# A change to a kernel

A Trainium2 kernel in Tile for eight cores. Each change is traced through the code before it is run; then its result is given, and at the end why.

## The inputs

From the reference program:

~~~python
kernel_name = 'mk_adaln_ffn_d1_seqx_r8_67c5cd'
~~~

The reference program's inputs, by name, type and shape, before any split over the cores:

~~~text
x: bfloat16 [64, 32, 512]
cond_512: bfloat16 [64, 64]
L0_cond_weights: bfloat16 [4, 32, 32, 3]
L0_cond_biases: bfloat16 [4, 32]
L0_cond_mod_w: bfloat16 [4, 32, 64]
L0_cond_mod_b: bfloat16 [4, 32]
L0_ffn_lora_A: bfloat16 [8, 16, 512]
L0_ffn_lora_B: bfloat16 [8, 512, 16]
L0_ffn_W: bfloat16 [512, 512]
L0_ffn_bias: bfloat16 [512]
L0_ffn_lora_weights: bfloat16 [8]
~~~

## The kernel

This version passes the check below.

~~~python
import numpy as np
import ml_dtypes
from concourse import mybir
from concourse.libnrt import (TRN2_NUM_CORES_PER_NODE, PhysicalAddress,
                              get_dma_mask_from_physical, logical_to_physical_core_id)
BF = mybir.dt.bfloat16
F32 = mybir.dt.float32
NODE = TRN2_NUM_CORES_PER_NODE
ALU = mybir.AluOpType
ACTF = mybir.ActivationFunctionType
EPS = 1e-8 * 288.0
BLUR = (0.125, 0.375, 0.375, 0.125)
def input_shard_spec():
    sh = ("core_a", "core_b", "hbm")
    return {"x": (sh, None, None), "cond_512": (sh, None)}
def bc(ap, axis, n):
    v = ap.unsqueeze(axis)
    shape = list(v.shape)
    shape[axis] = n
    return v.broadcast_to(shape)
def _consts():
    e32 = np.eye(32)
    ca = np.zeros((4, 32, 9, 32))
    for m in range(8):
        for k in range(3):
            if 0 <= m - k < 4:
                ca[k, :, m, :] = BLUR[m - k] * e32
    cu = np.zeros((4, 32, 5, 4, 32))
    for a in range(4):
        p, o = ((1, 0), (0, 1), (1, 1), (0, 2))[a]
        for i in range(3):
            for k in range(3):
                j = k - p - 1 + 2 * i
                if 0 <= j < 4:
                    cu[k, :, i + o, a, :] = 2 * BLUR[j] * e32
    sel = np.zeros((96, 3, 128))
    delta = np.zeros((96, 8))
    for s in range(8):
        for t in range(3):
            sel[t * 8 + s, 0, t] = 1
            sel[40 + t * 8 + s, 1, 125 + t] = 1
        sel[80 + s, 0, 3:] = 1
        sel[80 + s, 1, :125] = 1
        sel[80 + s, 2, :] = 1
    for r in range(88):
        delta[r, r % 8] = 1
    pat = np.zeros((128, 47))
    pat[:, 0:20] = 2.0
    pat[:, 0] = pat[:, 19] = 1.75
    pat[:, 22] = 2.0
    pat[:, 23:39] = 1.0
    pat[:, 41:47] = 1.0
    bfl = ml_dtypes.bfloat16
    early = ca.reshape(128, 288)[:96].astype(bfl)
    mid = np.concatenate([cu.reshape(128, 640), pat], 1)[:96].astype(bfl)
    late = np.concatenate([sel.reshape(96, 384), delta], 1).astype(bfl)
    return early, mid, late
def kernel(tc, ins, outs):
    nc = tc.nc
    x, style, out = ins["x"], ins["cond_512"], outs[0]
    cw, cbias = ins["L0_cond_weights"], ins["L0_cond_biases"]
    mw, mb = ins["L0_cond_mod_w"], ins["L0_cond_mod_b"]
    lA, lB = ins["L0_ffn_lora_A"], ins["L0_ffn_lora_B"]
    W, fbias, lw = ins["L0_ffn_W"], ins["L0_ffn_bias"], ins["L0_ffn_lora_weights"]
    np_early, np_mid, np_late = _consts()
    NE, NM, NL = np_early.shape[1], np_mid.shape[1], np_late.shape[1]
    d_early = nc.inline_tensor(np_early, name="k_early")
    d_mid = nc.inline_tensor(np_mid, name="k_mid")
    d_late = nc.inline_tensor(np_late, name="k_late")
    outr = out.rearrange("(b s) c l -> (s c) b l", s=4)
    V, SC, G, PE, SP = nc.vector, nc.scalar, nc.gpsimd, nc.tensor, nc.sync
    with tc.sbuf_pool(name="sb", bufs=1) as sb, tc.psum_pool(name="ps", bufs=1) as pp:
        ps = [pp.tile([128, 512], F32, name=f"ps{i}") for i in range(8)]
        def T(name, shape, dt=BF):
            return sb.tile(shape, dt, name=name)
        def flat(ap):
            return ap.rearrange("p a s -> p (a s)")
        wl = T("wl", [128, 32, 3])
        mwn = T("mwn", [128, 128])
        styn = T("styn", [128, 128])
        mwT = T("mwT", [65, 4, 4, 32])
        styT = T("styT", [65, 8])
        early = T("early", [96, NE])
        mid = T("mid", [96, NM])
        late = T("late", [96, NL])
        xed = T("xed", [32, 8, 14])
        xst = T("xst", [96, 8, 518])
        wn = T("wn", [128, 4, 512])
        an = T("an", [128, 512])
        bn = T("bn", [128, 8, 4, 16])
        lwc = T("lwc", [128, 1])
        bcol = T("bcol", [32, 4])
        xn = T("xn", [128, 2, 512])
        mine = T("mine", [128, 2, 512])
        identt = T("identt", [128, 128])
        onesq = T("onesq", [128, 128])
        ident = identt[:]
        i32 = identt[0:32, 0:32]
        ca = early[0:96, :]
        cu = mid[0:96, 0:640].rearrange("p (b m) -> p b m", b=5)
        pat1, pat2 = mid[0:32, 640:663], mid[0:32, 663:687]
        epsc = T("epsc", [128, 2], F32)
        r2 = T("r2", [128, 8, 32])
        r0 = T("r0", [128, 7, 32])
        r1 = T("r1", [128, 10, 32])
        xe = T("xe", [128, 16, 8])
        y0 = T("y0", [128, 16, 8])
        zt = T("zt", [128, 24, 8])
        wq = T("wq", [128, 2, 16, 8])
        lmask = T("lmask", [128, 2], F32)
        wt = T("wt", [96, 128])
        wtsq = T("wtsq", [96, 4, 4, 32])
        s32 = T("s32", [128, 4, 8], F32)
        s2 = T("s2", [128, 4, 8])
        sq = T("sq", [128, 4, 8], F32)
        d2 = T("d2", [128, 8], F32)
        g3 = T("g3", [128, 8], F32)
        g2 = T("g2", [128, 8], F32)
        g1 = T("g1", [128, 8], F32)
        sq10 = T("sq10", [128, 8], F32)
        E = T("E", [96, 2, 3, 4, 32])
        As = T("As", [128, 2, 4, 32])
        Ap = T("Ap", [128, 2, 2, 4, 32])
        Bp = T("Bp", [128, 2, 2, 4, 32])
        Dp = T("Dp", [128, 2, 2, 4, 32])
        fw = T("fw", [128, 480])
        fu = T("fu", [128, 288])
        bf32 = T("bf32", [32, 4], F32)
        bq = T("bq", [128, 4, 8])
        sb1 = T("sb1", [32, 8], F32)
        be1 = T("be1", [32, 23, 8], F32)
        bq2 = T("bq2", [128, 24, 8])
        b3p = T("b3p", [128, 12, 8])
        tmp2 = T("tmp2", [32, 23, 8], F32)
        S = T("S", [96, 8, 32])
        fb = T("fb", [128, 512])
        xnb = T("xnb", [128, 2, 512], F32)
        yc = T("yc", [128, 2, 4, 128], F32)
        lw2 = T("lw2", [128, 1], F32)
        FT = T("FT", [128, 4, 512])
        bo = T("bo", [128, 4, 128])
        bT = T("bT", [128, 512])
        q3c = T("q3c", [128, 2], F32)
        d3c = T("d3c", [128, 2], F32)
        yT = T("yT", [128, 2, 4, 128])
        wz = T("wz", [128, 128])
        pw, pq = ps[0], ps[1]
        ch = [ps[2], ps[3]]
        xr = x.rearrange("s c l -> c s l")
        Wr = W.rearrange("(b o) l -> o b l", o=128)
        def rr(t, b, n=4):
            return flat(t[:, b:b + n, :])
        def sc4(g, h, m):
            return bc(bc(g[:, 4 * h:4 * h + 4], 1, m), 3, 32)
        def msv(P, m):
            return P.rearrange("p (m s o) -> p m s o", m=m, s=4)
        def warm(n):
            for _ in range(n):
                PE.matmul(out=ps[7][:, 0:128], lhsT=wz[:], rhs=wz[:], start=True, stop=True)
        def ld_xst(h):
            for j in range(3):
                SP.dma_start(out=xst[32 * j:32 * j + 32, 4 * h:4 * h + 4, 4 - j:516 - j], in_=xr[:, 4 * h:4 * h + 4, :])
        def loads():
            V.memset(wz[:], 0.0)
            V.memset(styn[:], 0.0)
            V.memset(mwn[:, 64:128], 0.0)
            V.memset(onesq[:], 1.0)
            V.memset(epsc[:], EPS)
            V.memset(styT[:], 1.0)
            V.memset(xst[:, :, 0:4], 0.0)
            V.memset(xst[:, :, 514:518], 0.0)
            SP.dma_start(out=mwn[:, 0:64], in_=mw.rearrange("l c d -> (l c) d"))
            SP.dma_start(out=flat(wl[:]), in_=cw.rearrange("l o c k -> (l o) (c k)"))
            SP.dma_start(out=styn[0:8, 0:64], in_=style[:, :])
            SP.dma_start(out=mwT[64:65], in_=bc(mb[:, :].unsqueeze(0), 2, 4))
            SP.dma_start(out=early[:], in_=d_early[:, :])
            SP.dma_start(out=mid[:], in_=d_mid[:, :])
            SP.dma_start(out=bn[:].rearrange("p n q r -> p n (q r)"), in_=lB.rearrange("n (p q) r -> p n (q r)", q=4))
            SP.dma_start(out=wn[:, :, 0:256], in_=Wr[:, :, 0:256])
            SP.dma_start(out=lwc[:], in_=bc(lw[:], 1, 16), allow_slow_non_contiguous=True)
            SP.dma_start(out=an[:], in_=lA.rearrange("n r l -> (n r) l"))
            SP.dma_start(out=wn[:, :, 256:512], in_=Wr[:, :, 256:512])
            ld_xst(0)
            SP.dma_start(out=late[:], in_=d_late[:, :])
            ld_xst(1)
            SP.dma_start(out=fb[:], in_=fbias[:].partition_broadcast(128))
            for b in range(2):
                SP.dma_start(out=xn[:, b], in_=x[4 * b:4 * b + 4].rearrange("s c l -> (s c) l"))
        def early_consts():
            SC.activation(epsc[:, 1:2], epsc[:, 0:1], ACTF.Sqrt)
            G.affine_select(out=identt[:], in_=onesq[:], pattern=[[-1, 128]], compare_op=ALU.is_equal, fill=0.0,
                            base=0, channel_multiplier=1)
            V.memset(r2[:], 0.0)
            V.memset(r0[:], 0.0)
            V.memset(r1[:], 0.0)
            G.dma_start(out=bcol[:], in_=cbias.rearrange("l c -> c l"), allow_slow_non_contiguous=True)
            G.dma_start(out=xed[:, :, 0:7], in_=xr[:, :, 0:7], allow_slow_non_contiguous=True)
            G.dma_start(out=xed[:, :, 7:14], in_=xr[:, :, 505:512], allow_slow_non_contiguous=True)
            for t in (fw, fu, bq, bq2, b3p):
                V.memset(t[:], 0.0)
            V.memset(xe[:], 0.0)
            V.memset(y0[:], 0.0)
            V.memset(zt[:], 0.0)
            V.memset(wq[:], 0.0)
            V.memset(lmask[:, 0:1], 1.0)
            V.memset(lmask[0:3, 0:1], 0.0)
            V.memset(lmask[:, 1:2], 0.0)
            V.memset(lmask[0:125, 1:2], 1.0)
        def style_a():
            for i, P, eng in ((0, ps[1], V.tensor_copy), (1, ps[3], SC.copy)):
                PE.matmul(out=P[:, 0:64], lhsT=mwn[:], rhs=ident[:, 64 * i:64 * i + 64], start=True, stop=True)
                eng(mwT[0:64, 2 * i:2 * i + 2], bc(P[0:64, 0:64].rearrange("p (l c) -> p l c", l=2), 2, 4))
        def style_b():
            PE.matmul(out=ps[2][:, 0:8], lhsT=styn[:], rhs=ident[:, 0:8], start=True, stop=True)
            V.tensor_copy(styT[0:64, :], ps[2][0:64, 0:8])
        def wtrans():
            for k in range(3):
                PE.matmul(out=pw[32 * k:32 * k + 32, 0:128], lhsT=wl[:, :, k], rhs=ident, start=True, stop=True)
            V.tensor_copy(wt[:], pw[0:96, 0:128])
        def wsq():
            wv = bc(wt[:].rearrange("p (l c) -> p l c", l=4), 2, 4)
            V.tensor_tensor(wtsq[:], wv, wv, ALU.mult)
        def r2copy(lo, hi):
            for a in range(lo, hi):
                SC.copy(r2[32 * a:32 * a + 32, a:a + 3, :], wl[64:96].rearrange("p c k -> p k c"))
        def r0copy():
            for a in range(4):
                G.tensor_copy(r0[32 * a:32 * a + 32, a + 1:a + 4, :], wl[0:32].rearrange("p c k -> p k c"))
        def style_s():
            for l in range(4):
                PE.matmul(out=ps[6][:, 160 + 8 * l:168 + 8 * l], lhsT=mwT[:, l].rearrange("p r c -> p (r c)"), rhs=styT[:],
                          start=True, stop=True)
            SC.activation(flat(s2[:]), ps[6][:, 160:192], ACTF.Square)
            SC.copy(flat(s32[:]), ps[6][:, 160:192])
        def demod():
            for l in range(4):
                PE.matmul(out=pq[:, 192 + 8 * l:200 + 8 * l], lhsT=wtsq[:, l].rearrange("p r c -> p (r c)"),
                          rhs=s2[0:96, l, :], start=True, stop=True)
        def sqr():
            SC.activation(flat(sq[:]), pq[:, 192:224], ACTF.Sqrt, bias=epsc[:, 0:1])
        def g21():
            G.tensor_tensor(g2[:], s32[:, 2], s32[:, 1], ALU.mult)
        def sq10mul():
            G.tensor_tensor(sq10[:], sq[:, 1], sq[:, 0], ALU.mult)
        def amat():
            for m in range(2):
                PE.matmul(out=pw[:, 128 + 32 * m:160 + 32 * m], lhsT=ca[:, 128 * m:128 * m + 128],
                          rhs=wt[:, 96:128], start=True, stop=True)
        def r1mat():
            for b in range(5):
                PE.matmul(out=ps[5][:, 32 * b:32 * b + 32], lhsT=cu[:, b, :], rhs=wt[:, 32:64], start=True, stop=True)
        def r1c():
            SC.copy(r1[:, 2:7, :], ps[5][:, 0:160].rearrange("p (b o) -> p b o", b=5))
        def fwl():
            for k in range(3):
                PE.matmul(out=ps[4][0:32, 192 + 64 * k:256 + 64 * k], lhsT=wl[:, :, k],
                          rhs=ident.rearrange("p (l z) -> p l z", l=2)[:, :, 0:32], start=True, stop=True)
        def fwmat():
            for m in range(6):
                PE.matmul(out=ps[4][:, 32 * m:32 * m + 32], lhsT=ca[:, 32 * m:32 * m + 128], rhs=wt[:, 96:128],
                          start=True, stop=True)
        def fwc():
            SC.copy(fw[0:32, 0:384], ps[4][0:32, 0:384])
        def w02(l, k):
            c = 192 + 64 * k + 32 * (l == 2)
            return fw[:, c:c + 128]
        U = {(1, 0): 0, (1, 1): 32, (0, 0): 64, (1, 2): 96, (0, 1): 128, (0, 2): 160}
        def uf(p, i):
            return fu[:, U[p, i]:U[p, i] + 128]
        def fumat():
            c = 320
            for b in range(4):
                lo, hi = (32 if b == 3 else 0), (32 if b == 0 else 64)
                PE.matmul(out=ps[5][:, c:c + hi - lo], lhsT=rr(r1, b + 2), rhs=ident[:, lo:hi], start=True, stop=True)
                c += hi - lo
        def fuc():
            SC.copy(fu[0:32, 0:192], ps[5][0:32, 320:512])
        pa = pw[:, 128:192].rearrange("p (m o) -> p m o", m=2)
        def asmul(h):
            V.tensor_tensor(As[:], bc(pa, 2, 4), sc4(s32[:, 3], h, 2), ALU.mult)
        def apmul(h):
            if h == 0:
                V.tensor_tensor(Ap[:, 0], As[:], sc4(d2, 0, 2), ALU.mult)
            else:
                V.tensor_tensor(Ap[:, h], bc(pa, 2, 4), sc4(g3, h, 2), ALU.mult)
        def g3mul():
            V.tensor_tensor(g3[:], s32[:, 3], d2[:], ALU.mult)
        def d2r():
            V.reciprocal(d2[:], sq[:, 2])
        def g1r():
            V.reciprocal(g1[:], sq10[:])
        def d3r():
            V.reciprocal(d3c[:], q3c[:])
        def bmm(h):
            P, a0, a1 = ch[h], flat(Ap[:, h, 0]), flat(Ap[:, h, 1])
            PE.matmul(out=P[:, 0:128], lhsT=rr(r2, 0), rhs=a0, start=True, stop=True)
            PE.matmul(out=P[:, 128:256], lhsT=rr(r2, 4), rhs=a0, start=True, stop=False)
            PE.matmul(out=P[:, 128:256], lhsT=rr(r2, 0), rhs=a1, start=False, stop=True)
        def bmul(h):
            V.tensor_tensor(Bp[:, h], msv(ch[h][:, 0:256], 2), sc4(g2, h, 2), ALU.mult)
        def dmm(h):
            P, b0, b1 = ch[h], flat(Bp[:, h, 0]), flat(Bp[:, h, 1])
            PE.matmul(out=P[:, 0:128], lhsT=rr(r1, 2), rhs=b0, start=True, stop=False)
            PE.matmul(out=P[:, 0:128], lhsT=rr(r1, 0), rhs=b1, start=False, stop=True)
            PE.matmul(out=P[:, 128:256], lhsT=rr(r1, 6), rhs=b0, start=True, stop=False)
            PE.matmul(out=P[:, 128:256], lhsT=rr(r1, 4), rhs=b1, start=False, stop=True)
        def dmul(h):
            V.tensor_tensor(Dp[:, h], msv(ch[h][:, 0:256], 2), sc4(g1, h, 2), ALU.mult)
        def emm(h):
            P, d0, d1 = ch[h], flat(Dp[:, h, 0]), flat(Dp[:, h, 1])
            PE.matmul(out=P[0:96, 0:128], lhsT=rr(r0, 1, 3), rhs=d0, start=True, stop=True)
            PE.matmul(out=P[0:96, 128:256], lhsT=rr(r0, 4, 3), rhs=d0, start=True, stop=False)
            PE.matmul(out=P[0:96, 128:256], lhsT=rr(r0, 0, 3), rhs=d1, start=False, stop=True)
            PE.matmul(out=P[0:96, 256:384], lhsT=rr(r0, 3, 3), rhs=d1, start=True, stop=True)
        def emul(h):
            V.tensor_tensor(E[:, h], msv(ch[h][0:96, 0:384], 3), sc4(s32[0:96, 0], h, 3), ALU.mult)
        pe, psS = ps[5], ps[5]
        def xemul():
            V.tensor_tensor(xe[0:32, 1:15], xed[:].rearrange("p s q -> p q s"), bc(s32[0:32, 0], 1, 14), ALU.mult)
        def bias_a():
            G.tensor_copy(bf32[:], bcol[:])
        def bqm():
            G.tensor_tensor(bq[0:32], sq[0:32], bc(bf32[:], 2, 8), ALU.mult)
        def y015():
            G.tensor_tensor(y0[0:32, 15, :], bq[0:32, 0], g1[0:32], ALU.mult)
        def sb1m():
            G.tensor_tensor(sb1[:], s32[0:32, 2], bc(bf32[:, 1], 1, 8), ALU.mult)
        def be1m():
            G.tensor_tensor(be1[:], bc(sb1[:], 1, 23), bc(pat1, 2, 8), ALU.mult)
        def bq2m():
            G.tensor_tensor(bq2[0:32], bc(bq[0:32, 2], 1, 24), bc(pat2, 2, 8), ALU.mult)
        def b3pm():
            G.tensor_copy(b3p[0:32], bc(bq[0:32, 3], 1, 12))
        def d3col():
            for q in range(4):
                G.tensor_copy(q3c[32 * q:32 * q + 32], sq[32 * q:32 * q + 32, 3].rearrange("p (h s) -> p h s", h=2)[:, :, q])
        def edge0():
            o = pe[:, 0:96]
            PE.matmul(out=o, lhsT=ident, rhs=bc(bq[:, 0], 1, 12), start=True, stop=False)
            for k in range(3):
                PE.matmul(out=o.rearrange("p (w u s) -> p w u s", w=2, s=8), lhsT=w02(0, k),
                          rhs=xe[:].rearrange("p (w u) s -> p w u s", w=2)[:, :, k:k + 6, :], start=False, stop=(k == 2))
        def e0m():
            V.tensor_tensor(y0[0:32, 1:13], pe[0:32, 0:96].rearrange("p (u s) -> p u s", s=8), bc(g1[0:32], 1, 12), ALU.mult)
        pz = pe[:, 128:128 + 184].rearrange("p (z s) -> p z s", s=8)
        def edge1():
            pz5 = pe[:, 128:128 + 160].rearrange("p (w u q s) -> p w u q s", w=2, u=5, q=2)
            for p in range(2):
                for i in range(3):
                    rhs = y0[:, 0:14].rearrange("p (w u) s -> p w u s", w=2)[:, :, i:i + 5, :]
                    PE.matmul(out=pz5[:, :, :, p, :], lhsT=uf(p, i), rhs=rhs, start=(i == 0), stop=(i == 2))
            for i in range(3):
                PE.matmul(out=pz[:, 20:23], lhsT=uf(0, i), rhs=y0[:, 13:16], start=(i == 0), stop=(i == 2))
        def e1a():
            V.tensor_tensor(tmp2[:], pz[0:32], bc(g2[0:32], 1, 23), ALU.mult)
        def e1b():
            V.tensor_tensor(zt[0:32, 1:24], tmp2[:], be1[:], ALU.add)
        def edge2():
            o = pe[:, 320:512]
            PE.matmul(out=o, lhsT=ident, rhs=flat(bq2[:]), start=True, stop=False)
            for k in range(3):
                rhs = zt[:].rearrange("p (w u) s -> p w u s", w=2)[:, :, k:k + 8, :]
                PE.matmul(out=o[:, 0:128].rearrange("p (w u s) -> p w u s", w=2, s=8), lhsT=w02(2, k), rhs=rhs, start=False, stop=False)
            for k in range(3):
                PE.matmul(out=o[:, 144:192], lhsT=w02(2, k), rhs=bc(zt[:, 23], 1, 6), start=False, stop=(k == 2))
        def e2m():
            V.tensor_tensor(wq[0:32, :, 1:13].rearrange("p q h s -> p h q s"),
                            pe[0:32, 320:512].rearrange("p (h q s) -> p h q s", q=2, s=8),
                            bc(bc(g3[0:32], 1, 2), 1, 12), ALU.mult)
        def edge3():
            PE.matmul(out=psS[0:96, 0:32], lhsT=flat(b3p[:]), rhs=ident[:, 0:32], start=True, stop=False)
            for m in range(6):
                PE.matmul(out=psS[0:96, 0:32], lhsT=flat(wq[:, m % 2, m // 2:m // 2 + 12]), rhs=fw[:, 32 * m:32 * m + 32],
                          start=False, stop=(m == 5))
        def smul():
            V.tensor_tensor(S[:], bc(psS[0:96, 0:32], 1, 8), bc(late[:, 384:392], 2, 32), ALU.mult)
        def lora_a():
            G.tensor_scalar(lw2[:], lwc[:], 2.0, None, ALU.mult)
        def bom():
            V.tensor_copy(bo[:].rearrange("p q (n r) -> p q n r", n=8), bn[:].rearrange("p n q r -> p q n r"))
        def lora():
            for q in range(4):
                PE.matmul(out=ps[1][:].rearrange("p (o q) -> p o q", q=4)[:, :, q], lhsT=bo[:, q], rhs=ident, start=True, stop=True)
        def bTm():
            SC.activation(bT[:], ps[1][:], ACTF.Copy, scale=lw2[:, 0:1])
        FB = (6, 4, 0, 6)
        def ftr(lb):
            pf = ps[FB[lb]]
            for ob in range(4):
                PE.matmul(out=pf[:, 128 * ob:128 * ob + 128], lhsT=wn[:, ob, 128 * lb:128 * lb + 128], rhs=ident,
                          start=(ob == 0), stop=False, skip_group_check=True)
        def flora(lb):
            PE.matmul(out=ps[FB[lb]][:], lhsT=an[:, 128 * lb:128 * lb + 128], rhs=bT[:], start=False, stop=True, skip_group_check=True)
        def fevac(lb, eng=None):
            (eng or SC.copy)(FT[:, lb], ps[FB[lb]][:])
        CB = ((7, 2), (3, 7))
        LB = ((1, 2), (0, 3))
        def conv(h, j):
            P = ps[CB[h][j]]
            for i in range(2):
                lb = LB[j][i]
                for s in range(4):
                    o = P[:, 128 * i + 32 * s:128 * i + 32 * s + 32]
                    for g in range(3):
                        PE.matmul(out=o, lhsT=xst[:, 4 * h + s, 128 * lb + 3 * g:128 * lb + 3 * g + 128],
                                  rhs=E[:, h, g, s, :], start=(i == 0 and s == 0 and g == 0), stop=(g == 2),
                                  skip_group_check=True)
        def sedA():
            for i in range(2):
                PE.matmul(out=ps[1][:, 256 * i:256 * i + 256], lhsT=late[:, 128 * i:128 * i + 128], rhs=flat(S[:]),
                          start=True, stop=True)
        def sedB():
            PE.matmul(out=ps[5][:, 0:256], lhsT=late[:, 256:384], rhs=flat(S[:]), start=True, stop=True)
        def two(t, h, j):
            return t[:, h, 1:3] if j == 0 else t[:, h, 0:4:3]
        def ycopy(h, j):
            P = ps[CB[h][j]]
            src = P[:, 0:256].rearrange("p (b q) -> p b q", b=2)
            if j == 0:
                SC.copy(two(yc, h, 0), src)
            elif h == 0:
                V.tensor_tensor(two(yc, h, 1), src, bc(lmask[:], 2, 128), ALU.mult)
            else:
                for i in range(2):
                    SC.activation(yc[:, h, 3 * i], P[:, 128 * i:128 * i + 128], ACTF.Copy, scale=lmask[:, i:i + 1])
        def yevac(h, j):
            if j == 0:
                add = bc(ps[5][:, 128 * h:128 * h + 128], 1, 2)
            else:
                add = ps[1][:].rearrange("p (i q) -> p i q", i=2)[:, :, 128 * h:128 * h + 128]
            V.tensor_tensor(two(yT, h, j), two(yc, h, j), add, ALU.add)
        PB = ((4, 0), (6, 5))
        def ffn(h, c):
            for lb in (1, 2, 0, 3):
                PE.matmul(out=ps[PB[h][c]][:, 0:256], lhsT=yT[:, h, lb], rhs=FT[:, lb, 256 * c:256 * c + 256],
                          start=(lb == 1), stop=(lb == 3))
        def xnadd(h):
            G.tensor_tensor(xnb[:, h], xn[:, h], fb[:], ALU.add)
        def final(h, c):
            z = slice(256 * c, 256 * c + 256)
            V.scalar_tensor_tensor(mine[:, h, z], ps[PB[h][c]][:, 0:256], d3c[:, h:h + 1], xnb[:, h, z], ALU.mult, ALU.add)
        ET = mybir.EngineType
        with tc.manual_schedule(engines={ET.PE, ET.DVE, ET.Activation, ET.Pool, ET.SP}):
            loads()
            early_consts()
            warm(16)
            style_a()
            warm(2)
            wtrans()
            fwl()
            style_b()
            wsq()
            warm(4)
            style_s()
            r2copy(0, 2)
            bias_a()
            warm(4)
            amat()
            demod()
            sqr()
            asmul(0)
            warm(7)
            g21()
            r0copy()
            r2copy(2, 4)
            d2r()
            fwmat()
            apmul(0)
            r1mat()
            bqm()
            sq10mul()
            g3mul()
            r1c()
            bom()
            bq2m()
            bmm(0)
            apmul(1)
            fwc()
            lora()
            sb1m()
            bmul(0)
            fumat()
            d3col()
            bmm(1)
            xemul()
            fuc()
            ftr(0)
            g1r()
            dmm(0)
            lora_a()
            bmul(1)
            y015()
            edge0()
            bTm()
            be1m()
            d3r()
            ftr(1)
            e0m()
            dmm(1)
            dmul(0)
            b3pm()
            edge1()
            flora(1)
            e1a()
            flora(0)
            fevac(1)
            emm(0)
            e1b()
            ftr(2)
            emul(0)
            flora(2)
            fevac(0)
            edge2()
            dmul(1)
            fevac(2)
            conv(0, 0)
            e2m()
            edge3()
            conv(0, 1)
            ycopy(0, 0)
            smul()
            xnadd(0)
            emm(1)
            ycopy(0, 1)
            ftr(3)
            emul(1)
            flora(3)
            sedB()
            sedA()
            fevac(3)
            xnadd(1)
            yevac(0, 0)
            conv(1, 1)
            yevac(0, 1)
            ffn(0, 0)
            ycopy(1, 1)
            conv(1, 0)
            final(0, 0)
            yevac(1, 1)
            ffn(0, 1)
            ycopy(1, 0)
            yevac(1, 0)
            final(0, 1)
            ffn(1, 0)
            ffn(1, 1)
            final(1, 0)
            final(1, 1)
        recvS = [T(f"recvS{k}", [128, 3, 256]) for k in range(4)]
        recvX = [T(f"recvX{k}", [128, 4, 256]) for k in range(4)]
        allr = [r[:] for r in recvS + recvX]
        with tc.collective(replica_groups=[list(range(8))], shared_outs=allr, sems=8) as cc:
            for arm in tc.SwitchCoreId([mybir.EngineType.Pool], n=NODE):
                log = arm.logical
                rank = log % 8
                flag = arm.node_id_4 & 1
                root = PhysicalAddress.from_phys(logical_to_physical_core_id(log - rank, flag, trn_type="TRN2"))
                mask = get_dma_mask_from_physical(arm.pa.phys, root.phys)
                kw = dict(pid=root.pnc, routing_id=root.rid, dma_engine_mask=mask)
                if rank:
                    for k in range(4):
                        b, c = k // 2, k % 2
                        dst = recvS[k][:, rank - 1] if rank < 4 else recvX[k][:, rank - 4]
                        cc.remote_dma(dst, mine[:, b, 256 * c:256 * c + 256], remote_sem=cc.sems[k if rank < 4 else 4 + k], **kw)
                else:
                    cc.wait_entry_barrier(synchronizes=allr)
                    def total(lo, hi):
                        return sum(bin(get_dma_mask_from_physical(
                            logical_to_physical_core_id(log + r, flag, trn_type="TRN2"), root.phys)).count("1")
                            for r in range(lo, hi))
                    for k in range(4):
                        cc.wait_inc(cc.sems[k], total(1, 4), acquire=[recvS[k][:]])
                        cc.wait_inc(cc.sems[4 + k], total(4, 8), acquire=[recvX[k][:]])
        pid = SP.partition_id()
        with tc.If(pid == 0):
            def st_own(b, c):
                SP.dma_start(out=outr[:, b, 256 * c:256 * c + 256], in_=mine[:, b, 256 * c:256 * c + 256])
            def st_s(k):
                SP.dma_start(out=outr[:, k // 2 + 2:k // 2 + 8:2, 256 * (k % 2):256 * (k % 2) + 256], in_=recvS[k][:])
            def st_x(k):
                SP.dma_start(out=outr[:, k // 2 + 8:16:2, 256 * (k % 2):256 * (k % 2) + 256], in_=recvX[k][:])
            st_own(0, 0)
            st_s(0)
            st_own(0, 1)
            st_x(0)
            st_s(1)
            st_own(1, 0)
            st_x(1)
            st_s(2)
            st_own(1, 1)
            st_x(2)
            st_s(3)
            st_x(3)
~~~

## The check

Each version is built for the chip and then run in the instruction-level simulator with its race detector on. The run must end, and the outputs must be finite and agree with the reference within bounds. A version can fail by a data race, a semaphore race, a deadlock, NaN or inf, wrong values, a read of memory that it has not written, or a refusal by the build. The simulator fills memory that was never written with NaN and refuses most reads of bytes that still belong to an earlier tile. Tile gives a tile its slot at its first write; tiles of one tag take their slots in the order in which the code first writes them, while other ready work may be reordered; a deadlock over slots is found when the kernel is built.

## Change 1, to the kernel above

~~~diff
--- before.py
+++ after.py
@@ -1,6 +1,6 @@
 import numpy as np
 import ml_dtypes
-from concourse import mybir
+from concourse import bass, mybir
 from concourse.libnrt import (TRN2_NUM_CORES_PER_NODE, PhysicalAddress,
                               get_dma_mask_from_physical, logical_to_physical_core_id)
 BF = mybir.dt.bfloat16
@@ -12,7 +12,8 @@
 BLUR = (0.125, 0.375, 0.375, 0.125)
 def input_shard_spec():
     sh = ("core_a", "core_b", "hbm")
-    return {"x": (sh, None, None), "cond_512": (sh, None)}
+    return {"x": (sh, None, None), "cond_512": (sh, None),
+            "L0_ffn_W": (sh, None), "L0_ffn_lora_B": (None, sh, None)}
 def bc(ap, axis, n):
     v = ap.unsqueeze(axis)
     shape = list(v.shape)
@@ -83,9 +84,9 @@
         early = T("early", [96, NE])
         mid = T("mid", [96, NM])
         late = T("late", [96, NL])
-        xed = T("xed", [32, 8, 14])
+        xed = T("xed", [32, 8, 2, 7])
         xst = T("xst", [96, 8, 518])
-        wn = T("wn", [128, 4, 512])
+        wn = T("wn", [128, 512])
         an = T("an", [128, 512])
         bn = T("bn", [128, 8, 4, 16])
         lwc = T("lwc", [128, 1])
@@ -125,21 +126,19 @@
         Dp = T("Dp", [128, 2, 2, 4, 32])
         fw = T("fw", [128, 480])
         fu = T("fu", [128, 288])
-        bf32 = T("bf32", [32, 4], F32)
         bq = T("bq", [128, 4, 8])
         sb1 = T("sb1", [32, 8], F32)
-        be1 = T("be1", [32, 23, 8], F32)
         bq2 = T("bq2", [128, 24, 8])
         b3p = T("b3p", [128, 12, 8])
-        tmp2 = T("tmp2", [32, 23, 8], F32)
         S = T("S", [96, 8, 32])
         fb = T("fb", [128, 512])
         xnb = T("xnb", [128, 2, 512], F32)
         yc = T("yc", [128, 2, 4, 128], F32)
         lw2 = T("lw2", [128, 1], F32)
-        FT = T("FT", [128, 4, 512])
+        FT = T("FT", [128, 8, 4, 64])
+        ftl = T("ftl", [128, 4, 64])
         bo = T("bo", [128, 4, 128])
-        bT = T("bT", [128, 512])
+        bT = T("bT", [128, 64])
         q3c = T("q3c", [128, 2], F32)
         d3c = T("d3c", [128, 2], F32)
         yT = T("yT", [128, 2, 4, 128])
@@ -147,7 +146,6 @@
         pw, pq = ps[0], ps[1]
         ch = [ps[2], ps[3]]
         xr = x.rearrange("s c l -> c s l")
-        Wr = W.rearrange("(b o) l -> o b l", o=128)
         def rr(t, b, n=4):
             return flat(t[:, b:b + n, :])
         def sc4(g, h, m):
@@ -166,6 +164,8 @@
             V.memset(mwn[:, 64:128], 0.0)
             V.memset(onesq[:], 1.0)
             V.memset(epsc[:], EPS)
+            V.memset(wn[64:128], 0.0)
+            V.memset(bn[:], 0.0)
             V.memset(styT[:], 1.0)
             V.memset(xst[:, :, 0:4], 0.0)
             V.memset(xst[:, :, 514:518], 0.0)
@@ -175,17 +175,15 @@
             SP.dma_start(out=mwT[64:65], in_=bc(mb[:, :].unsqueeze(0), 2, 4))
             SP.dma_start(out=early[:], in_=d_early[:, :])
             SP.dma_start(out=mid[:], in_=d_mid[:, :])
-            SP.dma_start(out=bn[:].rearrange("p n q r -> p n (q r)"), in_=lB.rearrange("n (p q) r -> p n (q r)", q=4))
-            SP.dma_start(out=wn[:, :, 0:256], in_=Wr[:, :, 0:256])
-            SP.dma_start(out=lwc[:], in_=bc(lw[:], 1, 16), allow_slow_non_contiguous=True)
+            SP.dma_start(out=wn[0:64], in_=W[:, :])
+            SP.dma_start(out=bn[0:16].rearrange("p n q r -> p n (q r)"), in_=lB.rearrange("n (p q) r -> p n (q r)", q=4))
             SP.dma_start(out=an[:], in_=lA.rearrange("n r l -> (n r) l"))
-            SP.dma_start(out=wn[:, :, 256:512], in_=Wr[:, :, 256:512])
+            SP.dma_start(out=fb[:], in_=fbias[:].partition_broadcast(128))
+            SP.dma_start(out=xn[:, 0], in_=x[0:4].rearrange("s c l -> (s c) l"))
             ld_xst(0)
             SP.dma_start(out=late[:], in_=d_late[:, :])
+            SP.dma_start(out=xn[:, 1], in_=x[4:8].rearrange("s c l -> (s c) l"))
             ld_xst(1)
-            SP.dma_start(out=fb[:], in_=fbias[:].partition_broadcast(128))
-            for b in range(2):
-                SP.dma_start(out=xn[:, b], in_=x[4 * b:4 * b + 4].rearrange("s c l -> (s c) l"))
         def early_consts():
             SC.activation(epsc[:, 1:2], epsc[:, 0:1], ACTF.Sqrt)
             G.affine_select(out=identt[:], in_=onesq[:], pattern=[[-1, 128]], compare_op=ALU.is_equal, fill=0.0,
@@ -193,9 +191,10 @@
             V.memset(r2[:], 0.0)
             V.memset(r0[:], 0.0)
             V.memset(r1[:], 0.0)
+            win = bass.AP(x, 0, [[512, 32], [16384, 8], [505, 2], [1, 7]])
+            G.dma_start(out=xed[:], in_=win, allow_slow_non_contiguous=True)
             G.dma_start(out=bcol[:], in_=cbias.rearrange("l c -> c l"), allow_slow_non_contiguous=True)
-            G.dma_start(out=xed[:, :, 0:7], in_=xr[:, :, 0:7], allow_slow_non_contiguous=True)
-            G.dma_start(out=xed[:, :, 7:14], in_=xr[:, :, 505:512], allow_slow_non_contiguous=True)
+            G.dma_start(out=lwc[:], in_=bc(lw[:], 1, 16), allow_slow_non_contiguous=True)
             for t in (fw, fu, bq, bq2, b3p):
                 V.memset(t[:], 0.0)
             V.memset(xe[:], 0.0)
@@ -253,14 +252,14 @@
             SC.copy(r1[:, 2:7, :], ps[5][:, 0:160].rearrange("p (b o) -> p b o", b=5))
         def fwl():
             for k in range(3):
-                PE.matmul(out=ps[4][0:32, 192 + 64 * k:256 + 64 * k], lhsT=wl[:, :, k],
+                PE.matmul(out=ps[4][0:64, 192 + 64 * k:256 + 64 * k], lhsT=bc(wl[:, :, k], 1, 2),
                           rhs=ident.rearrange("p (l z) -> p l z", l=2)[:, :, 0:32], start=True, stop=True)
         def fwmat():
             for m in range(6):
                 PE.matmul(out=ps[4][:, 32 * m:32 * m + 32], lhsT=ca[:, 32 * m:32 * m + 128], rhs=wt[:, 96:128],
                           start=True, stop=True)
         def fwc():
-            SC.copy(fw[0:32, 0:384], ps[4][0:32, 0:384])
+            SC.copy(fw[0:64, 0:384], ps[4][0:64, 0:384])
         def w02(l, k):
             c = 192 + 64 * k + 32 * (l == 2)
             return fw[:, c:c + 128]
@@ -316,17 +315,15 @@
             V.tensor_tensor(E[:, h], msv(ch[h][0:96, 0:384], 3), sc4(s32[0:96, 0], h, 3), ALU.mult)
         pe, psS = ps[5], ps[5]
         def xemul():
-            V.tensor_tensor(xe[0:32, 1:15], xed[:].rearrange("p s q -> p q s"), bc(s32[0:32, 0], 1, 14), ALU.mult)
-        def bias_a():
-            G.tensor_copy(bf32[:], bcol[:])
+            V.tensor_tensor(xe[0:32, 1:15], xed[:].rearrange("p s w q -> p (w q) s"), bc(s32[0:32, 0], 1, 14), ALU.mult)
         def bqm():
-            G.tensor_tensor(bq[0:32], sq[0:32], bc(bf32[:], 2, 8), ALU.mult)
+            G.tensor_tensor(bq[0:32], sq[0:32], bc(bcol[:], 2, 8), ALU.mult)
         def y015():
             G.tensor_tensor(y0[0:32, 15, :], bq[0:32, 0], g1[0:32], ALU.mult)
         def sb1m():
-            G.tensor_tensor(sb1[:], s32[0:32, 2], bc(bf32[:, 1], 1, 8), ALU.mult)
+            G.tensor_tensor(sb1[:], s32[0:32, 2], bc(bcol[:, 1], 1, 8), ALU.mult)
         def be1m():
-            G.tensor_tensor(be1[:], bc(sb1[:], 1, 23), bc(pat1, 2, 8), ALU.mult)
+            G.tensor_tensor(zt[32:64, 1:24], bc(sb1[:], 1, 23), bc(pat1, 2, 8), ALU.mult)
         def bq2m():
             G.tensor_tensor(bq2[0:32], bc(bq[0:32, 2], 1, 24), bc(pat2, 2, 8), ALU.mult)
         def b3pm():
@@ -352,11 +349,9 @@
             for i in range(3):
                 PE.matmul(out=pz[:, 20:23], lhsT=uf(0, i), rhs=y0[:, 13:16], start=(i == 0), stop=(i == 2))
         def e1a():
-            V.tensor_tensor(tmp2[:], pz[0:32], bc(g2[0:32], 1, 23), ALU.mult)
-        def e1b():
-            V.tensor_tensor(zt[0:32, 1:24], tmp2[:], be1[:], ALU.add)
+            V.tensor_tensor(zt[0:32, 1:24], pz[0:32], bc(g2[0:32], 1, 23), ALU.mult)
         def edge2():
-            o = pe[:, 320:512]
+            o = ps[1][:, 320:512]
             PE.matmul(out=o, lhsT=ident, rhs=flat(bq2[:]), start=True, stop=False)
             for k in range(3):
                 rhs = zt[:].rearrange("p (w u) s -> p w u s", w=2)[:, :, k:k + 8, :]
@@ -365,7 +360,7 @@
                 PE.matmul(out=o[:, 144:192], lhsT=w02(2, k), rhs=bc(zt[:, 23], 1, 6), start=False, stop=(k == 2))
         def e2m():
             V.tensor_tensor(wq[0:32, :, 1:13].rearrange("p q h s -> p h q s"),
-                            pe[0:32, 320:512].rearrange("p (h q s) -> p h q s", q=2, s=8),
+                            ps[1][0:32, 320:512].rearrange("p (h q s) -> p h q s", q=2, s=8),
                             bc(bc(g3[0:32], 1, 2), 1, 12), ALU.mult)
         def edge3():
             PE.matmul(out=psS[0:96, 0:32], lhsT=flat(b3p[:]), rhs=ident[:, 0:32], start=True, stop=False)
@@ -380,19 +375,24 @@
             V.tensor_copy(bo[:].rearrange("p q (n r) -> p q n r", n=8), bn[:].rearrange("p n q r -> p q n r"))
         def lora():
             for q in range(4):
-                PE.matmul(out=ps[1][:].rearrange("p (o q) -> p o q", q=4)[:, :, q], lhsT=bo[:, q], rhs=ident, start=True, stop=True)
+                PE.matmul(out=ps[1][:, 0:64].rearrange("p (o q) -> p o q", q=4)[:, :, q], lhsT=bo[:, q],
+                          rhs=ident[:, 0:16], start=True, stop=True)
         def bTm():
-            SC.activation(bT[:], ps[1][:], ACTF.Copy, scale=lw2[:, 0:1])
-        FB = (6, 4, 0, 6)
-        def ftr(lb):
-            pf = ps[FB[lb]]
-            for ob in range(4):
-                PE.matmul(out=pf[:, 128 * ob:128 * ob + 128], lhsT=wn[:, ob, 128 * lb:128 * lb + 128], rhs=ident,
-                          start=(ob == 0), stop=False, skip_group_check=True)
-        def flora(lb):
-            PE.matmul(out=ps[FB[lb]][:], lhsT=an[:, 128 * lb:128 * lb + 128], rhs=bT[:], start=False, stop=True, skip_group_check=True)
-        def fevac(lb, eng=None):
-            (eng or SC.copy)(FT[:, lb], ps[FB[lb]][:])
+            SC.activation(bT[:], ps[1][:, 0:64], ACTF.Copy, scale=lw2[:, 0:1])
+        def ftr():
+            for lb in range(4):
+                PE.matmul(out=ps[6][:, 64 * lb:64 * lb + 64], lhsT=wn[:, 128 * lb:128 * lb + 128], rhs=ident[:, 0:64],
+                          start=(lb == 0), stop=False, skip_group_check=True)
+        def flora():
+            for lb in range(4):
+                PE.matmul(out=ps[6][:, 64 * lb:64 * lb + 64], lhsT=an[:, 128 * lb:128 * lb + 128], rhs=bT[:],
+                          start=False, stop=(lb == 3), skip_group_check=True)
+        def fevac():
+            SC.copy(ftl[:].rearrange("p b o -> p (b o)"), ps[6][:, 0:256])
+        def fsend():
+            cc.remote_dma_broadcast_einops(FT[:].rearrange("p r b o -> p r (b o)"), ftl[:].rearrange("p b o -> p (b o)"),
+                                           remote_sem=cc.sems[8], repeat="R p f -> S p R f")
+            cc.wait_inc(cc.sems[8], 16, acquire=[FT[:]])
         CB = ((7, 2), (3, 7))
         LB = ((1, 2), (0, 3))
         def conv(h, j):
@@ -429,126 +429,115 @@
             else:
                 add = ps[1][:].rearrange("p (i q) -> p i q", i=2)[:, :, 128 * h:128 * h + 128]
             V.tensor_tensor(two(yT, h, j), two(yc, h, j), add, ALU.add)
-        PB = ((4, 0), (6, 5))
+        PB = ((4, 6), (0, 5))
         def ffn(h, c):
             for lb in (1, 2, 0, 3):
-                PE.matmul(out=ps[PB[h][c]][:, 0:256], lhsT=yT[:, h, lb], rhs=FT[:, lb, 256 * c:256 * c + 256],
+                PE.matmul(out=ps[PB[h][c]][:, 0:256], lhsT=yT[:, h, lb], rhs=FT[:, 4 * c:4 * c + 4, lb, :],
                           start=(lb == 1), stop=(lb == 3))
-        def xnadd(h):
-            G.tensor_tensor(xnb[:, h], xn[:, h], fb[:], ALU.add)
+        def xnadd(h, c):
+            z = slice(256 * c, 256 * c + 256)
+            G.tensor_tensor(xnb[:, h, z], xn[:, h, z], fb[:, z], ALU.add)
         def final(h, c):
             z = slice(256 * c, 256 * c + 256)
             V.scalar_tensor_tensor(mine[:, h, z], ps[PB[h][c]][:, 0:256], d3c[:, h:h + 1], xnb[:, h, z], ALU.mult, ALU.add)
-        ET = mybir.EngineType
-        with tc.manual_schedule(engines={ET.PE, ET.DVE, ET.Activation, ET.Pool, ET.SP}):
-            loads()
-            early_consts()
-            warm(16)
-            style_a()
-            warm(2)
-            wtrans()
-            fwl()
-            style_b()
-            wsq()
-            warm(4)
-            style_s()
-            r2copy(0, 2)
-            bias_a()
-            warm(4)
-            amat()
-            demod()
-            sqr()
-            asmul(0)
-            warm(7)
-            g21()
-            r0copy()
-            r2copy(2, 4)
-            d2r()
-            fwmat()
-            apmul(0)
-            r1mat()
-            bqm()
-            sq10mul()
-            g3mul()
-            r1c()
-            bom()
-            bq2m()
-            bmm(0)
-            apmul(1)
-            fwc()
-            lora()
-            sb1m()
-            bmul(0)
-            fumat()
-            d3col()
-            bmm(1)
-            xemul()
-            fuc()
-            ftr(0)
-            g1r()
-            dmm(0)
-            lora_a()
-            bmul(1)
-            y015()
-            edge0()
-            bTm()
-            be1m()
-            d3r()
-            ftr(1)
-            e0m()
-            dmm(1)
-            dmul(0)
-            b3pm()
-            edge1()
-            flora(1)
-            e1a()
-            flora(0)
-            fevac(1)
-            emm(0)
-            e1b()
-            ftr(2)
-            emul(0)
-            flora(2)
-            fevac(0)
-            edge2()
-            dmul(1)
-            fevac(2)
-            conv(0, 0)
-            e2m()
-            edge3()
-            conv(0, 1)
-            ycopy(0, 0)
-            smul()
-            xnadd(0)
-            emm(1)
-            ycopy(0, 1)
-            ftr(3)
-            emul(1)
-            flora(3)
-            sedB()
-            sedA()
-            fevac(3)
-            xnadd(1)
-            yevac(0, 0)
-            conv(1, 1)
-            yevac(0, 1)
-            ffn(0, 0)
-            ycopy(1, 1)
-            conv(1, 0)
-            final(0, 0)
-            yevac(1, 1)
-            ffn(0, 1)
-            ycopy(1, 0)
-            yevac(1, 0)
-            final(0, 1)
-            ffn(1, 0)
-            ffn(1, 1)
-            final(1, 0)
-            final(1, 1)
         recvS = [T(f"recvS{k}", [128, 3, 256]) for k in range(4)]
         recvX = [T(f"recvX{k}", [128, 4, 256]) for k in range(4)]
         allr = [r[:] for r in recvS + recvX]
-        with tc.collective(replica_groups=[list(range(8))], shared_outs=allr, sems=8) as cc:
+        with tc.collective(replica_groups=[list(range(8))], shared_outs=allr + [FT[:]], sems=9) as cc:
+            ET = mybir.EngineType
+            with tc.manual_schedule(engines={ET.PE, ET.DVE, ET.Activation, ET.Pool, ET.SP}):
+                loads()
+                early_consts()
+                warm(16)
+                style_a()
+                warm(2)
+                wtrans()
+                fwl()
+                style_b()
+                wsq()
+                warm(4)
+                style_s()
+                r2copy(0, 2)
+                warm(4)
+                amat()
+                demod()
+                sqr()
+                asmul(0)
+                warm(7)
+                g21()
+                r0copy()
+                r2copy(2, 4)
+                d2r()
+                xemul()
+                r1mat()
+                apmul(0)
+                fwmat()
+                sq10mul()
+                r1c()
+                sb1m()
+                g3mul()
+                bom()
+                bqm()
+                bmm(0)
+                fwc()
+                lora_a()
+                apmul(1)
+                fumat()
+                b3pm()
+                lora()
+                g1r()
+                d3col()
+                fuc()
+                bmul(0)
+                bmm(1)
+                bTm()
+                edge0()
+                y015()
+                bmul(1)
+                dmm(0)
+                bq2m()
+                d3r()
+                e0m()
+                dmm(1)
+                be1m()
+                dmul(0)
+                edge1()
+                dmul(1)
+                emm(0)
+                xnadd(0, 0)
+                e1a()
+                emm(1)
+                emul(0)
+                edge2()
+                xnadd(0, 1)
+                conv(0, 0)
+                e2m()
+                emul(1)
+                edge3()
+                conv(0, 1)
+                ycopy(0, 0)
+                xnadd(1, 1)
+                smul()
+                sedB()
+                xnadd(1, 0)
+                sedA()
+                ycopy(0, 1)
+                yevac(0, 0)
+                conv(1, 1)
+                yevac(0, 1)
+                ffn(0, 0)
+                ycopy(1, 1)
+                conv(1, 0)
+                final(0, 0)
+                yevac(1, 1)
+                ffn(0, 1)
+                ycopy(1, 0)
+                yevac(1, 0)
+                final(0, 1)
+                ffn(1, 0)
+                ffn(1, 1)
+                final(1, 0)
+                final(1, 1)
             for arm in tc.SwitchCoreId([mybir.EngineType.Pool], n=NODE):
                 log = arm.logical
                 rank = log % 8
~~~

### Trace

1. The hunks in the diff's order.
 - Import of `bass`.
 - `input_shard_spec` shards `L0_ffn_W` by rows and `L0_ffn_lora_B` on its middle axis.
 - `xed` becomes `[32, 8, 2, 7]`, and `wn` becomes `[128, 512]`.
 - `bf32`, `be1` and `tmp2` go. `FT` becomes `[128, 8, 4, 64]`, `ftl` is new, and `bT` is `[128, 64]`.
 - `Wr` goes.
 - `loads` gains memsets of `wn[64:128]` and `bn`, loads only the shard rows, and is reordered.
 - `early_consts` loads `xed` through a hand-built access pattern and moves `lwc` to the Pool queue.
 - `fwl` and `fwc` widen to 64 partitions.
 - `be1m` writes `zt[32:64]`, `e1a` writes `zt[0:32]`, and `e1b` goes.
 - `edge2` and `e2m` move from bank 5 to `ps[1]` columns 320:512.
 - `lora` and `bTm` narrow to 64 columns. `ftr`, `flora` and `fevac` are rewritten on bank 6, and `fsend` is new.
 - `PB` becomes `((4, 6), (0, 5))`, `ffn` reads the new `FT` layout, and `xnadd` splits by column half.
 - The collective now encloses the schedule, with `FT` in `shared_outs` and nine semaphores. The call list is reordered.

2. Shards. W has 512 rows over eight cores, so 64 rows land in `wn[0:64]`, and rows 64:128 are zeroed. The lora B shard has 64 rows. With q = 4 that gives p = 16, which matches `bn[0:16]`, and the rest is zeroed. `lora` uses `ident[:, 0:16]`, so `(o q)` gives 16 × 4 = 64 columns. The shapes agree.

3. `win`: steps `[512, 32], [16384, 8], [505, 2], [1, 7]` on x of shape (8, 32, 512). The channel step is 512 and the sample step is 32 × 512 = 16384. The windows start at 0 and 505, and the largest index is 31·512 + 7·16384 + 505 + 6 = 131071, the last element. The access is in bounds and on the DRAM side. Whether the constructor takes `x` as its first argument is not printed. `xemul` flattens `(w q)` to 14, as before.

4. `bcol` is read directly by `bqm` and `sb1m`. It is loaded in `early_consts` before both, on a DMA whose wait Tile supplies. The operand is bf16 in SBUF on GpSimd, which is allowed.

5. `fwl`: does the doubled weight fill 64 output rows? `bc(wl[:, :, k], 1, 2)` is [128, 2, 32], so M = 64 into `ps[4][0:64, 192+64k : 256+64k]`, columns 192:384. `fwmat` covers columns 0:192 on all 128 partitions, so `fwc` over `[0:64, 0:384]` reads only written words. All of these matmuls start their own groups and finish in one instruction, so clearing bits does no damage.

6. Edge bias: rows 32:64 of `fw` now repeat the weights, and `zt[32:64, 1:24]` holds sb1·pat1, so the contraction in `edge2` adds the former `be1` term. `xe` and `wq` rows 32:64 stay zero from their memsets, so `edge0` and `edge3` see no extra term. `be1m` and `e1a` both come before `edge2` in the list. The linear identity holds, with bf16 rounding of each part.

7. Bank 1: is anything in `ps[1]` overwritten while still needed? `demod` uses columns 192:224 and `sqr` reads them early. `lora` writes 0:64 and `bTm` reads that before `edge2` is listed. `edge2` writes 320:512, `e2m` reads it, and `sedA` overwrites the bank afterwards. Inside `edge2`, one `start=True` covers all 192 columns and the rest accumulate. This closes in the call order.

8. Bank 5: `edge0` 0:96, `edge1` 128:312, `edge3` 0:32, then `sedB`. `r1c` and `fuc` read before `edge0`. `ffn(1, 1)` comes after both `yevac(h, 0)` calls. No overlap is left open.

9. `ffn`: rhs `FT[:, 4*c:4*c+4, lb, :]` is [128, 4, 64], so 256 columns, matching `ps[PB[h][c]][:, 0:256]`. Core r's 64 rows of W sit at `FT[:, r]`, so c = 0 takes ranks 0 to 3. The shape is legal.

10. Who writes `FT` before `ffn(0, 0)`? The only line naming it as a destination is in `fsend`: `cc.remote_dma_broadcast_einops(FT[:]..., ftl[:]..., remote_sem=cc.sems[8], ...)`. `ftl` is written only in `fevac`, which reads `ps[6][:, 0:256]` as filled by `ftr` and `flora`.

11. Are these four called? The old list had `ftr(0)`, `ftr(1)`, `flora(1)`, `fevac(1)` and others, all removed with the block. Walking the new list: after `bTm()` come `edge0()`, `y015()`, `bmul(1)`, `dmm(0)`, `bq2m()`, `d3r()`, `e0m()`. Then from `dmm(1)` through `emul(0)`, `edge2()`, both `conv(0, ·)`, `smul()`, `sedB()`, `sedA()`, `yevac(0, 0)`, `conv(1, 1)`, `yevac(0, 1)`, `ffn(0, 0)`. None of `ftr()`, `flora()`, `fevac()` or `fsend()` stands anywhere in it.

12. Could another line supply the bytes? The lines after the schedule fill `recvS` and `recvX` through `cc.sems[0..7]` only. `shared_outs=allr + [FT[:]]` declares the buffer for remote writes but sends nothing. No memset of `FT` exists. `wn`, `an` and `bT` are prepared and never consumed.

13. First trip: `ffn(0, 0)` with lb = 1 streams `FT[:, 0:4, 1, :]` as the moving operand, which no instruction on any core has written. The same holds for lb = 2, 0 and 3, for c = 1, and for h = 1. No wait on `cc.sems[8]` is issued either, so there is no hang from it; the read simply goes ahead on unwritten memory.

14. `xnadd` is listed as (0, 0), (0, 1), (1, 1), (1, 0), so all four quarters exist before `final`. `d3c` comes from `d3r` after `d3col`. These close.

15. Weighing: the unwritten `FT` is certain on every schedule and meets the check at the first `ffn` matmul, either as an uninitialized read or as a tile read without any write. The constructor of `win` is a lesser build doubt. The forecast is a read of memory that was never written.

Verdict before the run: it reads memory that it has not written, or goes out of bounds (chance of passing: 3 in 100).

### Result

The version was refused by the build.

~~~text
AssertionError: matmul: the stationary operand (lhsT) lowers to [[96, 128], [0, 2], [3, 32]], which must be a [K, M] pattern with exactly one free dimension (got 3 dims including the partition dim); slice or rearrange lhsT so its free dims merge (the compiler back end: "RHS AP can only have one free dimension")
~~~

## Trying a fix

The message says that a stationary operand lowers to [[96, 128], [0, 2], [3, 32]], with two free dimensions where one is allowed. That is `bc(wl[:, :, k], 1, 2)` in `fwl`: row pitch 96, a zero step for the two copies, step 3 over 32 channels. Steps 0 and 3 cannot merge. The change introduced this operand to fill rows 32:64. A repair must supply those rows with two 32-column stationary operands, written to partitions 0:32 and 32:64; keeping the duplicate in PSUM leaves `fwc` and `edge2` as they are. No other printed `lhsT` has two unmergeable free dimensions. Separately, steps 10 to 13 found `ftr`, `flora`, `fevac` and `fsend` uncalled, so `FT` stays unwritten; the schedule needs those calls after `bTm` and before `ffn(0, 0)`.

~~~diff
--- before.py
+++ after.py
@@ -253,6 +253,7 @@
         def fwl():
             for k in range(3):
-                PE.matmul(out=ps[4][0:64, 192 + 64 * k:256 + 64 * k], lhsT=bc(wl[:, :, k], 1, 2),
-                          rhs=ident.rearrange("p (l z) -> p l z", l=2)[:, :, 0:32], start=True, stop=True)
+                for j in range(2):
+                    PE.matmul(out=ps[4][32 * j:32 * j + 32, 192 + 64 * k:256 + 64 * k], lhsT=wl[:, :, k],
+                              rhs=ident.rearrange("p (l z) -> p l z", l=2)[:, :, 0:32], start=True, stop=True)
         def fwmat():
             for m in range(6):
@@ -492,8 +493,12 @@
                 bmm(1)
                 bTm()
+                ftr()
                 edge0()
                 y015()
                 bmul(1)
                 dmm(0)
+                flora()
+                fevac()
+                fsend()
                 bq2m()
                 d3r()
~~~

Each `fwl` stationary operand now has one free dimension, and its output starts at partition 0 or 32, as in `wtrans`. `ftr` follows the last reads of bank 6 by `style_s`, `flora` follows `bTm`, and `fsend` announces 16 on `cc.sems[8]` before `ffn` reads `FT`. The risks are the untested broadcast pattern, the manual schedule inside the collective, and core 0's later `wait_entry_barrier`, which names only `allr`. A pass is more likely than not. Chance of passing: 66 in 100.

The patched version was refused by the build.

~~~text
ValueError: Unable to balance aps with more than 3 dims for APs xed_116 and x with shapes [32, 16, 1, 7] and [32, 8, 2, 7]; aps [[112, 32], [7, 16], [1, 1], [1, 7]] and [[512, 32], [16384, 8], [505, 2], [1, 7]]
Generated at kernel.py:195
ant_traceback:   File "test.py", line 546, in test_kernel
_ret = kernel(tc, ins, outs)
File "kernel.py", line 451, in kernel
early_consts()
File "kernel.py", line 195, in early_consts
G.dma_start(out=xed[:], in_=win, allow_slow_non_contiguous=True)
I-217:  PL DMACopy out=[sym_ap(xed_116)] in=[sym_ap(x)] queue=qPoolDynamic mode=Copy oob_is_err=True cce_op=AluOpType.bypass single_packet=False ant_dge_precooked=False  update:S[DMASW0_88]+=16 layer=timed_kernel
~~~

### A second try, on top of the first

The first fault is gone: the message no longer names `lhsT`, and a fault it hid now shows. The DMA of `early_consts` into `xed[:]` cannot be balanced. The `xed` side has row pitch 112 and merges 8 samples × 2 windows into [7, 16]. The `x` side keeps [16384, 8], [505, 2], [1, 7], because two windows span 2 × 505 = 1010 elements, not the sample step 16384. With the 32 channels it needs four dimensions, above the limit of 3. Step 3 checked only bounds. The line `win = bass.AP(...)` set this off. A repair has to give each transfer three dimensions: one DMA per window, channel, sample and column, into `xed[:, :, w]`. That keeps the new `xed` layout, the Pool queue and `xemul`. The other changed loads need at most three.

~~~diff
--- before.py
+++ after.py
@@ -192,6 +192,6 @@
             V.memset(r0[:], 0.0)
             V.memset(r1[:], 0.0)
-            win = bass.AP(x, 0, [[512, 32], [16384, 8], [505, 2], [1, 7]])
-            G.dma_start(out=xed[:], in_=win, allow_slow_non_contiguous=True)
+            for w in range(2):
+                G.dma_start(out=xed[:, :, w], in_=xr[:, :, 505 * w:505 * w + 7], allow_slow_non_contiguous=True)
             G.dma_start(out=bcol[:], in_=cbias.rearrange("l c -> c l"), allow_slow_non_contiguous=True)
             G.dma_start(out=lwc[:], in_=bc(lw[:], 1, 16), allow_slow_non_contiguous=True)
~~~

Each transfer is 32 channels × 8 samples × 7 columns. Its `xed` side steps 112, 14 and 1, its `x` side 512, 16384 and 1, the same patterns as the two loads of the passing kernel. The windows start at 0 and 505 and fill all of `xed`. The patch adds one DMA on the Pool queue. What remains open is hidden faults: the broadcast into `FT`, its ordering against core 0's entry barrier, and the bf16 rounding of the edge bias. Chance of passing: 71 in 100.

The patched version passed the check.

The run confirms three-dimensional loads into `xed` and, together, the two-column-tile `fwl` and the four added calls; it tested none of them alone, and the patched version was not run on a chip. The patch cures both refusals. It gives up loading `xed` in one DMA and leaves `bass` unused. Try 1's "must supply" is too strong: doubling `wl` in SBUF was another place to mend. Try 2's "Step 3 checked only bounds" is too narrow, since that step also doubted the constructor and followed `xemul`. Try 1's "needs those calls after `bTm`" is false for `ftr`, which does not read `bT`.

## Why change 1 failed

The first refusal rests on a rule that the message itself states: the stationary operand may have "exactly one free dimension". A repeated view adds a step of 0, which cannot merge with a stepped channel axis. The passing kernel's `lhsT=wl[:, :, k]` had the channel axis alone.

The second refusal rests on the limit that its message states for balancing the two sides of a DMA: a copy must come down to at most three dimensions. On each side a dimension pair merges only where that side steps evenly through it. Here the windows merge with the samples in `xed` but not in `x`. The passing kernel was protected by issuing one load per window, which left channel, sample and column.

Both limits belong to the build. Neither depends on the order of events, so no wait or reordering could have answered either message.

On a chip. The build refuses this version, so no program exists and nothing reaches a chip.

The trace in hindsight. Step 5 went wrong. It asked whether the doubled weight fills 64 rows, counted "[128, 2, 32], so M = 64", and checked only the output side: its columns, its written words and its groups. That a broadcast view is a legal stationary operand was assumed. The steps follow from `wl` and `bc` and show two dims that cannot merge; the limit itself is printed only in the message.

Step 6's "rows 32:64 of `fw` now repeat the weights" is true only of columns 192:384. In columns 0:192 those rows hold the next 32-row block of `fwmat`, and in `edge3` they meet zero rows of `wq`, so the result does not change.

Step 3 checked the bounds of `win` and doubted its constructor. The constructor was accepted: the second message prints its four pairs. What refused it was the number of dimensions, which the step had written out but not compared with the layout of `xed`.

Steps 10 to 13 found a real further fault: none of the four `FT` calls stands in the list, so `ffn` would read an `FT` that nothing wrote. No run showed it, because the build refused first and the first try added the calls; the patched version has all four and passes. Step 13's "no hang" holds: the `wait_inc` in `fsend` announces a count that this core's later accesses to the acquired buffer wait for, and with `fsend()` uncalled none is announced on `cc.sems[8]`. Step 15 went wrong in saying that the unwritten `FT` "meets the check at the first `ffn` matmul": the build refused the `fwl` operand, and a build refusal precedes any run.

To carry over. When a change widens a matmul by broadcasting its `lhsT`, or joins two loads through a hand-built access pattern, write out the step and count pairs of each operand and check which dims merge, besides the output shape and the bounds. Without `DoubleRow`, the `lhsT` must come down to one free dimension, and each side of the copy, once the two are balanced, to at most three dimensions.
